# A change to a kernel

A Trainium2 kernel in raw Bass for eight cores. Each change is traced through the code before it is run; then its result is given, and at the end why.

## The reference

~~~python
import numpy as np
import jax
import jax.numpy as jnp
def _softmax(x, axis=-1):
    return jax.nn.softmax(x, axis=axis)
def _gelu(x):
    return jax.nn.gelu(x, approximate=True)
def _silu(x):
    return jax.nn.silu(x)
def _sigmoid(x):
    return jax.nn.sigmoid(x)
def _layernorm(x, axis=-1, eps=1e-5):
    m = jnp.mean(x, axis=axis, keepdims=True)
    v = jnp.var(x, axis=axis, keepdims=True)
    return (x - m) / jnp.sqrt(v + eps)
def _scatter_add(tgt, idx, src, axis=0):
    return tgt.at[idx].add(src)
def _segment_sum(src, seg, n):
    return jax.ops.segment_sum(src, seg, n)
kernel_name = 'mk_seq_preln_d1_jaxref_1024_676e24'
def setup_inputs(seed: int = 0):
    np.random.seed(seed)
    _w = jnp.asarray
    def _L0_attn_setup():
        import jax, jax.numpy as jnp
        import numpy as np
        key = jax.random.key(seed)
        k1, k2, k3 = jax.random.split(key, 3)
        B, S, D, N = (2, 2048, 1024, 16)
        H = D // N
        x = jax.random.normal(k1, (B, S, D), dtype=jnp.float32)
        W_qkv = jax.random.normal(k2, (N, D, 3 * H), dtype=jnp.float32) / np.sqrt(D).astype(np.float32)
        W_out = jax.random.normal(k3, (N, H, D), dtype=jnp.float32) / np.sqrt(D).astype(np.float32)
        return {'x': x, 'W_qkv': W_qkv, 'W_out': W_out}
    _L0_attn_in = _L0_attn_setup()
    def _L0_ffn_setup():
        import jax, jax.numpy as jnp
        import numpy as np
        B, S, D = (4, 2048, 1024)
        N_EXPERTS, EXPERT_SIZE = (16, 256)
        WIDTH = N_EXPERTS * EXPERT_SIZE
        key = jax.random.key(seed)
        k_x, k_w1, k_w2, k_g = jax.random.split(key, 4)
        x = jax.random.normal(k_x, (B, S, D), dtype=jnp.float32)
        w1 = jax.random.normal(k_w1, (D, WIDTH), dtype=jnp.float32) / np.sqrt(D).astype(np.float32)
        b1 = jnp.zeros((WIDTH,), dtype=jnp.float32)
        w2 = jax.random.normal(k_w2, (WIDTH, D), dtype=jnp.float32) / np.sqrt(WIDTH).astype(np.float32)
        b2 = jnp.zeros((D,), dtype=jnp.float32)
        return {'x': x, 'w1': w1, 'b1': b1, 'w2': w2, 'b2': b2}
    _L0_ffn_in = _L0_ffn_setup()
    _d = {
        "L0_attn_x": _L0_attn_in["x"],
        "L0_attn_W_qkv": _L0_attn_in["W_qkv"],
        "L0_attn_W_out": _L0_attn_in["W_out"],
        "L0_ffn_w1": _L0_ffn_in["w1"],
        "L0_ffn_b1": _L0_ffn_in["b1"],
        "L0_ffn_w2": _L0_ffn_in["w2"],
        "L0_ffn_b2": _L0_ffn_in["b2"],
    }
    _x0 = _d["L0_attn_x"]
    _d["L0_attn_x"] = jax.random.normal(jax.random.fold_in(jax.random.key(seed), 1), (8, 2048, 1024), dtype=_x0.dtype)
    del _x0
    return _d
def reference(L0_attn_x, L0_attn_W_qkv, L0_attn_W_out, L0_ffn_w1, L0_ffn_b1, L0_ffn_w2, L0_ffn_b2):
    def _L0_attn_ref(x, W_qkv, W_out):
        import jax, jax.numpy as jnp
        import numpy as np
        B, S, D = x.shape
        head_dim = W_qkv.shape[-1] // 3
        qkv = jnp.einsum('bsd,ndh->bnsh', x, W_qkv)
        q, k, v = jnp.split(qkv, 3, axis=-1)
        scale = jnp.asarray(1.0 / np.sqrt(head_dim), dtype=x.dtype)
        attn = jnp.einsum('bnqh,bnkh->bnqk', q, k) * scale
        mask = jnp.asarray(-10000000000.0, dtype=x.dtype) * (1.0 - jnp.tril(jnp.ones((S, S), dtype=x.dtype)))
        attn = jax.nn.softmax(attn + mask, axis=-1)
        out = jnp.einsum('bnqk,bnkh->bnqh', attn, v)
        out = out.reshape(B, -1, S)
        return jnp.einsum('bds,nhd->bsd', out, W_out)
    def _L0_ffn_ref(x, w1, b1, w2, b2):
        import jax, jax.numpy as jnp
        import numpy as np
        B, S, D = (4, 2048, 1024)
        N_EXPERTS, EXPERT_SIZE = (16, 256)
        WIDTH = N_EXPERTS * EXPERT_SIZE
        h = jax.nn.relu(jnp.einsum('bsd,dw->bsw', x, w1) + b1)
        return jnp.einsum('bsw,wd->bsd', h, w2) + b2
    x = L0_attn_x
    x = x + _L0_attn_ref(_layernorm(x, axis=-1), L0_attn_W_qkv, L0_attn_W_out)
    x = x + _L0_ffn_ref(_layernorm(x, axis=-1), L0_ffn_w1, L0_ffn_b1, L0_ffn_w2, L0_ffn_b2)
    return x
~~~

## The kernel

This version passes the check below.

~~~python
import numpy as np
from contextlib import ExitStack
import concourse.bass as bass
import concourse.mybir as mybir
from concourse.bass_utils import run_bass_kernel_spmd
F32 = mybir.dt.float32
BF16 = mybir.dt.bfloat16
AF = mybir.ActivationFunctionType
ALU = mybir.AluOpType
AP = bass.AP
S = 2048
D = 1024
NH = 16
HD = 64
NPAIR = NH // 2
TC = 16
DC = 8
W1N = 4096
NWW = 32
TF = 512
NG = S // TF
EPS = 1e-5
NEG = -1e10
STEPS = [(qb, j) for qb in range(4) for j in range(4 * qb + 4)]
NST = len(STEPS)
NSTEP = NPAIR * NST
NP = 8
NCAST, CAST = 16, 4
STATS0 = {270: (0, 0), 271: (1, 0), 272: (2, 0), 273: (3, 0),
          300: (0, 1), 301: (1, 1), 302: (2, 1), 303: (3, 1)}
PLAG = 2
ORDER = """
    ppfff - fffab ff
    pppppppp ff ffff ab ff pp pppp pppppppp
    ppfff ff fffa bfff ffp pfpppp pppp ppff pppp pp
    pppp ppffff
    ffff aff bfff ffpp fpppp pppp ppfpf pfff pppp fff
    ffpp pff pff pf f ppppppp
""".split()
ORDER_6 = """
    ppf fff fabff pp
    pppppp f ffff ab ff pp pp ppffppp
    ppppppp ff ff fafb ff fpppp ppfp ppp pppp pp
    ppp pppfpp
    - - ab ff pfp pfppfp pppp ppv vpp pppp
    vpppv vp pppv v vpp ppp
""".split()
ORDER_7 = """
    ppvvvvvvvv - ab fffppfpppp
    ppffff fffffa bfff pp pppp ppv vvv vvvv
    pppppp ppff fff fffa bfff ffpp ppfff pp pppp pp
    p pppppvpp
    ppp p v vab - ppvp pppv v pppppp ppv
    pvpp ppppp ppp - - ppppp
""".split()
ORDERS = [ORDER] * (NPAIR - 2) + [ORDER_6, ORDER_7]
assert all(len(o) == NST for o in ORDERS)
def pv_half(i):
    return 2 * (i // 4) + i % 2, i % 4 // 2
def in_order():
    num = {"p": -PLAG, "f": 0, "a": -1, "b": -1, "v": 0}
    end = {"p": 2 * NSTEP, "f": 64 * (NPAIR - 1), "a": 4 * NPAIR, "b": 4 * NPAIR, "v": 32}
    rows = []
    for n in range(NSTEP + 1):
        row = []
        for what in ORDERS[n // NST][n % NST].strip("-") if n < NSTEP else "p" * PLAG + "ab":
            if 0 <= num[what] < end[what]:
                row.append((what, num[what]))
            num[what] += 1
        rows.append(row)
    return rows
ITEMS = in_order()
FILLS = [(w, i // (16 if w == "f" else 8)) for row in ITEMS for w, i in row
         if w == "f" and i % 16 == 0 or w == "v" and i % 8 == 0]
FILL_BEFORE = dict(zip(FILLS[1:], FILLS))
LAST = [n for n in range(NSTEP) if STEPS[n % NST][1] == 4 * STEPS[n % NST][0] + 3]
def step_cols(n):
    pair, si = divmod(n, NST)
    qb, j = STEPS[si]
    qlo = max(128 * j, 512 * qb)
    return pair, qb, j, qlo, 512 * (qb + 1) - qlo, qlo - 512 * qb
def build_program():
    nc = bass.Bass("TRN2", target_bir_lowering=False)
    x_d = nc.dram_tensor("x", [S, D], F32, kind="ExternalInput")
    wqk_d = nc.dram_tensor("wqk", [NPAIR, 128, DC * 256], F32, kind="ExternalInput")
    wv_d = nc.dram_tensor("wv", [2, 128, DC * 512], F32, kind="ExternalInput")
    wout_d = nc.dram_tensor("wout", [NH, HD, D], F32, kind="ExternalInput")
    w1_d = nc.dram_tensor("w1", [D, W1N], F32, kind="ExternalInput")
    b1_d = nc.dram_tensor("b1", [128, NWW], F32, kind="ExternalInput")
    w2_d = nc.dram_tensor("w2", [W1N, D], F32, kind="ExternalInput")
    b2_d = nc.dram_tensor("b2", [1, D], F32, kind="ExternalInput")
    identf_d = nc.dram_tensor("identf", [128, 128], F32, kind="ExternalInput")
    maskd_d = nc.dram_tensor("maskd", [128, 290], F32, kind="ExternalInput")
    y_d = nc.dram_tensor("y", [S, D], F32, kind="ExternalOutput")
    w1b_d = nc.dram_tensor("w1b", [8, 128, DC * 512], BF16, kind="Internal")
    w2b_d = nc.dram_tensor("w2b", [128, NWW * D], BF16, kind="Internal")
    with ExitStack() as ctx:
        def sb(name, shape, dt):
            return ctx.enter_context(nc.sbuf_tensor(name, shape, dt))
        def sem(name):
            return ctx.enter_context(nc.semaphore(name))
        x_sb = sb("x_sb", [128, TC, D], F32)
        lnf_sb = sb("lnf_sb", [128, DC, S], BF16)
        wstage = sb("wstage", [128, 8, 1024], BF16)
        identb = sb("identb_sb", [128, 128], BF16)
        maskd = sb("maskd_sb", [128, 290], BF16)
        b1c_sb = sb("b1c_sb", [128, NWW], F32)
        with nc.sbuf_tensor("wqk0_sb", [128, DC * 256], BF16) as wqk0_sb:
            pass
        b2_sb = sb("b2_sb", [128, D], F32)
        wbq_sb = sb("wbq_sb", [128, 4 * NH * 4, 2], F32)
        lntm_sb = sb("lntm_sb", [128, 4, D], BF16)
        bst_sb = sb("bst_sb", [128, 2, 12], F32)
        bst0_sb = sb("bst0_sb", [128, 4, 18], F32)
        bag_sb = sb("bag_sb", [128, 16, 2], F32)
        rsd_sb = sb("rsd_sb", [128, 16, 2], F32)
        rec_sb = sb("rec_sb", [128, 8], F32)
        rw_sb = sb("rw_sb", [128, 8, 2], F32)
        cst_sb = sb("cst_sb", [128, 2], F32)
        actx = ExitStack()
        def asb(name, shape, dt):
            return actx.enter_context(nc.sbuf_tensor(name, shape, dt))
        v_all = asb("v_all", [128, TC, NPAIR, 132], BF16)
        qpair = asb("qpair", [128, 2, S], BF16)
        with nc.sbuf_tensor("k0_sb", [128, S], BF16):
            with nc.sbuf_tensor("wf_sb", [128, 3, 2048], F32) as wf_sb:
                pass
            with nc.sbuf_tensor("wout_sb", [128, DC, D], BF16) as wout_sb:
                pass
        kpair = asb("kpair", [128, 2, S], BF16)
        p_sb = asb("p_sb", [128, NP, 1024], BF16)
        obf_sb = asb("obf_sb", [128, 2, 8, 128], BF16)
        ones_sb = asb("ones_sb", [128, 128], BF16)
        wv7_sb = asb("wv7_sb", [128, DC, 128], BF16)
        wtmp_sb = asb("wtmp_sb", [128, 4 * NH * 4], F32)
        actx.close()
        w2hi_sb = sb("w2hi_sb", [128, 16, D], BF16)
        h1_sb = sb("h1_sb", [128, NWW, TF], BF16)
        lnf2_sb = sb("lnf2_sb", [128, 2, DC, TF], BF16)
        with nc.psum_tensor([128, 8, 1024], BF16) as arenab:
            pass
        arena = ctx.enter_context(nc.psum_tensor([128, 8, 512], F32))
        AR = 8 * 512
        def bankap(b, n=512, row0=0, rows=128):
            return AP(arena, row0 * AR + b * 512, [[AR, rows], [1, n]])
        def w2ap(ww, col):
            if ww < 16:
                return AP(lnf_sb, ww * D + col, [[16 * D, 128], [1, 512]])
            return AP(w2hi_sb, (ww - 16) * D + col, [[16 * D, 128], [1, 512]])
        def slotap(s, dims):
            return AP(wstage, s * 1024, [[8 * 1024, 128]] + dims)
        x_in = [sem(f"x_in{c}") for c in range(TC)]
        cst_in, mask_in, b1_in = sem("cst_in"), sem("mask_in"), sem("b1_in")
        wout_in = [sem(f"wout_in{i}") for i in range(4)]
        wv0_in = [sem(f"wv0_in{i}") for i in range(2)]
        wv1_in, wv7_in = sem("wv1_in"), sem("wv7_in")
        wqk0_in = sem("wqk0_in")
        wqk_in = [sem(f"wqk_in{i}") for i in range(4)]
        w1_cast, w2_cast = sem("w1_cast"), sem("w2_cast")
        w1b_in = [sem(f"w1b_in{i}") for i in range(2)]
        w2b_in = [sem(f"w2b_in{i}") for i in range(4)]
        b2_in, y_out = sem("b2_in"), sem("y_out")
        pe_wb, pe_tp, pe_v, pe_qk = sem("pe_wb"), sem("pe_tp"), sem("pe_v"), sem("pe_qk")
        pe_s, pe_fh, pe_f = sem("pe_s"), sem("pe_fh"), sem("pe_f")
        pe_pvh, pe_pv = sem("pe_pvh"), sem("pe_pv")
        pe_th, pe_t = sem("pe_th"), sem("pe_t")
        pe_vh, pe_vl = sem("pe_vh"), sem("pe_vl")
        pe_f1, pe_f2 = sem("pe_f1"), sem("pe_f2")
        act_qk, act_w = sem("act_qk"), sem("act_w")
        act_rstd, act_lnf, act_v = sem("act_rstd"), sem("act_lnf"), sem("act_v")
        act_p = sem("act_p")
        dve_init, dve_wb, dve_st = sem("dve_init"), sem("dve_wb"), sem("dve_st")
        dve_ln, dve_q, dve_w = sem("dve_ln"), sem("dve_q"), sem("dve_w")
        dve_k, dve_o, dve_t = sem("dve_k"), sem("dve_o"), sem("dve_t")
        dve_v = sem("dve_v")
        dve_h1, dve_y = sem("dve_h1"), sem("dve_y")
        pool_b2, pool_ones = sem("pool_b2"), sem("pool_ones")
        def at(ins, of, value):
            ins._wait_ge(of, value)
            return ins
        def sync(e):
            for c in range(TC):
                if c == 4:
                    e.dma_start(
                        wf_sb[:, 0, :], AP(wqk_d, 0, [[DC * 256, 128], [1, DC * 256]])
                    ).then_inc(wqk0_in, 16)
                    for i in range(2):
                        e.dma_start(
                            wf_sb[:, 1 + i, :], AP(wv_d, 2048 * i, [[DC * 512, 128], [1, 2048]])
                        ).then_inc(wv0_in[i], 16)
                e.dma_start(
                    x_sb[:, c, :], AP(x_d, c * 128 * D, [[D, 128], [1, D]])
                ).then_inc(x_in[c], 16)
            e.dma_start(b1c_sb[:, :], b1_d.ap()).then_inc(b1_in, 16)
            def w1_load(n):
                e.dma_start(
                    slotap(4 * (n % 2), [[1, DC * 512]]),
                    AP(w1b_d, (n % 8) * 128 * DC * 512, [[DC * 512, 128], [1, DC * 512]]),
                ).then_inc(w1b_in[n % 2], 16)
            e.wait_ge(w1_cast, 16 * 32)
            for n in range(2):
                e.wait_ge(pe_f, 24 + 4 * n)
                w1_load(n)
            e.wait_ge(w2_cast, 16 * 32)
            e.wait_ge(pe_vl, 4)
            for i in range(4):
                if i == 2:
                    e.wait_ge(pe_pv, NSTEP)
                buf = lnf_sb if i < 2 else w2hi_sb
                e.dma_start(
                    AP(buf, (i % 2) * 8 * D, [[16 * D, 128], [1, 8 * D]]),
                    AP(w2b_d, i * 8 * D, [[NWW * D, 128], [1, 8 * D]]),
                ).then_inc(w2b_in[i], 16)
            for g in range(NG):
                for n in range(8 * g + 2, min(8 * g + 10, 8 * NG)):
                    e.wait_ge(pe_f1, 4 * (n - 2) + 4)
                    w1_load(n)
                for i in range(8 * g, 8 * g + 8):
                    e.wait_ge(dve_y, i + 1)
                    e.dma_start(
                        AP(y_d, (i // 2) * 128 * D + 512 * (i % 2), [[D, 128], [1, 512]]),
                        x_sb[:, i // 2, 512 * (i % 2):512 * (i % 2) + 512],
                    ).then_inc(y_out, 16)
            e.wait_ge(b1_in, 16)
            for c in range(TC):
                e.wait_ge(x_in[c], 16)
            for i in range(4):
                e.wait_ge(w2b_in[i], 16)
            for i in range(2):
                e.wait_ge(w1b_in[i], 16 * 16)
            e.wait_ge(y_out, 16 * 8 * NG)
        def gpsimd(e):
            e.dma_start(identb[:, :], identf_d.ap()).then_inc(cst_in, 16)
            e.memset(
                AP(v_all, 64, [[TC * NPAIR * 132, 128], [66, TC * NPAIR * 2], [1, 1]]), 1.0
            ).then_inc(pool_ones)
            e.wait_ge(x_in[11], 16)
            e.dma_start(maskd[:, :], maskd_d.ap()).then_inc(mask_in, 16)
            e.dma_start(
                slotap(4, [[384, DC], [1, 384]]),
                AP(wv_d, 128 * DC * 512, [[DC * 512, 128], [512, DC], [1, 384]]),
            ).then_inc(wv1_in, 16)
            e.wait_ge(x_in[TC - 1], 16)
            e.wait_ge(dve_w, 1)
            e.wait_ge(act_w, 2)
            for k in range(4):
                e.dma_start(
                    wout_sb[:, 2 * k:2 * k + 2, :],
                    AP(wout_d, k * 256 * D, [[D, 128], [128 * D, 2], [1, D]]),
                ).then_inc(wout_in[k], 16)
            e.dma_start(
                wv7_sb[:, :, :],
                AP(wv_d, 128 * DC * 512 + 384, [[DC * 512, 128], [512, DC], [1, 128]]),
            ).then_inc(wv7_in, 16)
            for n in range(1, NPAIR):
                if n <= 4:
                    e.wait_ge(pe_v, TC if n <= 2 else 2 * TC)
                else:
                    e.wait_ge(pe_f, 4 * (n - 4))
                e.dma_start(
                    slotap(2 * ((n - 1) % 4), [[1, DC * 256]]),
                    AP(wqk_d, n * 128 * DC * 256, [[DC * 256, 128], [1, DC * 256]]),
                ).then_inc(wqk_in[(n - 1) % 4], 16)
                if n == 4:
                    e.dma_start(b2_sb[:, :], AP(b2_d, 0, [[0, 128], [1, D]])).then_inc(b2_in, 16)
                for i in range(NCAST * max(n - 4, 0), NCAST * max(n - 3, 0)):
                    e.wait_ge(pe_s, CAST * i + 1)
                    if i < 32:
                        k, q = divmod(i, 4)
                        e.dma_start(
                            AP(w1b_d, k * 128 * DC * 512 + 1024 * q,
                               [[DC * 512, 128], [512, 2], [1, 512]]),
                            AP(w1_d, 512 * k + 256 * q * W1N,
                               [[W1N, 128], [128 * W1N, 2], [1, 512]]),
                        ).then_inc(w1_cast, 16)
                    else:
                        e.dma_start(
                            AP(w2b_d, (i - 32) * D, [[NWW * D, 128], [1, D]]),
                            AP(w2_d, (i - 32) * 128 * D, [[D, 128], [1, D]]),
                        ).then_inc(w2_cast, 16)
            e.wait_ge(b2_in, 16)
            for c in range(TC):
                e.wait_ge(dve_ln, TC + 4 * (c // 4) + 4)
                e.tensor_add(x_sb[:, c, :], x_sb[:, c, :], b2_sb[:, :]).then_inc(pool_b2)
            e.wait_ge(cst_in, 16)
            e.wait_ge(mask_in, 16)
            e.wait_ge(w1_cast, 16 * 32)
            e.wait_ge(w2_cast, 16 * 32)
            for i in range(4):
                e.wait_ge(wout_in[i], 16)
            e.wait_ge(wv1_in, 16)
            e.wait_ge(wv7_in, 16)
            for i in range(4):
                e.wait_ge(wqk_in[i], 32 if i < 3 else 16)
        def tensor(e):
            def transposes(buf, bank):
                for dc in range(DC):
                    mm = e.transpose(
                        AP(arenab, bank * 1024 + dc * 128, [[2 * AR, 128], [1, 128]]),
                        lntm_sb[:, buf, dc * 128:(dc + 1) * 128], identb[:, :])
                mm.then_inc(pe_tp)
            def ln1_transposes(c):
                e.wait_ge(dve_ln, c + 1)
                if c >= 2:
                    e.wait_ge(act_lnf, c - 1)
                transposes(c % 4, c % 2)
            def v_half(u):
                h, c = divmod(u, TC)
                if u == TC:
                    e.wait_ge(wv1_in, 16)
                if h == 0:
                    e.wait_ge(act_lnf, c + 1)
                for dc in range(DC):
                    if u == 0 and dc % 4 == 0:
                        e.wait_ge(act_w, dc // 4 + 1)
                    cols = 384 if h else 512
                    mm = e.matmul(
                        bankap(2 + u % 4, cols),
                        lnf_sb[:, dc, c * 128:(c + 1) * 128],
                        AP(wstage, 4 * h * 1024 + dc * cols, [[8 * 1024, 128], [1, cols]]),
                        start=(dc == 0), stop=(dc == DC - 1),
                        skip_group_check=True)
                    if dc == 0 and u >= 4:
                        at(mm, act_v, u - 3)
                mm.then_inc(pe_v)
            def qk_first(m):
                ch, dc = divmod(m, DC)
                g, isk = ch // 2, ch % 2
                if m == 0:
                    e.wait_ge(dve_w, 1)
                if dc == 0:
                    e.wait_ge(act_lnf, 4 * g + 4)
                if dc == 0 and ch >= 2:
                    e.wait_ge(act_qk, ch - 1)
                mm = e.matmul(
                    bankap(6 + isk),
                    wqk0_sb[:, dc * 256 + isk * 128:dc * 256 + isk * 128 + 128],
                    lnf_sb[:, dc, g * 512:(g + 1) * 512],
                    start=(dc == 0), stop=(dc == DC - 1), skip_group_check=True)
                if dc == DC - 1:
                    mm.then_inc(pe_qk)
            def qk(pair, m):
                g, u = divmod(m, 16)
                turn, dc = u // 8, u % 8
                done = 4 * (pair - 1) + g
                if m == 0:
                    e.wait_ge(wqk_in[(pair - 1) % 4], 16 * ((pair - 1) // 4 + 1))
                if u == 0 and done == 0:
                    e.wait_ge(act_qk, 8)
                for isk in range(2):
                    r = 64 * (isk ^ turn)
                    mm = e.matmul(
                        bankap(6 + isk),
                        AP(wstage, r * 8192 + ((pair - 1) % 4) * 2048 + dc * 256 + isk * 128,
                           [[8 * 1024, 64], [1, 128]]),
                        lnf_sb[r:r + 64, dc, g * 512:(g + 1) * 512],
                        start=(u == 0), stop=(u == 15), skip_group_check=True)
                    if u == 0 and done > 0:
                        fill_bank(mm, isk, ("f", done))
                    if u == 8 and isk == 0:
                        at(mm, pe_fh, done + 1)
                if u == 7:
                    mm.then_inc(pe_fh)
                if u == 15:
                    mm.then_inc(pe_f)
            def fill_bank(mm, bank, fill):
                what, i = FILL_BEFORE[fill]
                if what == "v":
                    at(mm, dve_v, i + 1)
                else:
                    at(mm, dve_k if bank else dve_q, i + 1)
            def v_last(m):
                i, q = divmod(m, 8)
                turn, half = q // 4, q % 4 // 2
                if m == 0:
                    e.wait_ge(wv7_in, 16)
                for dc in range(4 * (q % 2), 4 * (q % 2) + 4):
                    for b in range(2):
                        r, c = 64 * (b ^ turn), 4 * i + 2 * b + half
                        mm = e.matmul(
                            AP(arena, (6 + b) * 512 + 128 * half, [[AR, 128], [1, 128]]),
                            lnf_sb[r:r + 64, dc, c * 128:(c + 1) * 128],
                            wv7_sb[r:r + 64, dc, :],
                            start=(q == 0 and dc == 0), stop=(turn == 1 and dc == DC - 1),
                            skip_group_check=True)
                        if q == 0 and dc == 0:
                            fill_bank(mm, b, ("v", i))
                        elif q == 4 and dc == 0 and b == 0:
                            at(mm, pe_vh, i + 1)
                if q == 3:
                    mm.then_inc(pe_vh)
                if q == 7:
                    mm.then_inc(pe_vl)
            def score(n):
                pair, qb, j, qlo, w, off = step_cols(n)
                pr, bank = pair % 2, 2 * (n % 2)
                if j == 0 and pair == 0:
                    e.wait_ge(act_qk, 2 * qb + 2)
                elif j == 0:
                    e.wait_ge(dve_q, 4 * (pair - 1) + qb + 1)
                    e.wait_ge(dve_k, 4 * (pair - 1) + qb + 1)
                for h in range(2):
                    mm = e.matmul(
                        AP(arena, (bank + h) * 512 + off, [[AR, 128], [1, w]]),
                        kpair[h * 64:(h + 1) * 64, pr, j * 128:(j + 1) * 128],
                        qpair[h * 64:(h + 1) * 64, pr, qlo:qlo + w],
                        start=True, stop=True, skip_group_check=True)
                    if h == 0 and n >= 2:
                        at(mm, act_p, n - 1)
                if qlo == 128 * j:
                    if n == 0:
                        e.wait_ge(mask_in, 16)
                    for i in range(2):
                        for h in range(2):
                            mm = e.matmul(
                                AP(arena, (bank + h) * 512 + off + 64 * i, [[AR, 128], [1, 64]]),
                                maskd[h * 64:(h + 1) * 64, 128 * i:128 * i + 128],
                                identb[h * 64:(h + 1) * 64, h * 64:(h + 1) * 64],
                                start=False, stop=True, skip_group_check=True)
                mm.then_inc(pe_s)
            def pv(half):
                n, k = pv_half(half)
                pair, qb, j, _, _, off = step_cols(n)
                turn = k ^ (n // 2 & 1)
                if k == 0 and j == 0 and n > 0:
                    e.wait_ge(dve_t, 4 * pair + qb)
                if k == 0 and j == 4 * qb and pair == NPAIR - 1:
                    e.wait_ge(dve_v, qb + 1)
                for i in range(off // 128, 4):
                    for h in range(2):
                        r = 64 * (h ^ turn)
                        mm = e.matmul(
                            AP(arena, (4 + h) * 512 + 128 * i, [[AR, 128], [1, 65]]),
                            AP(p_sb, r * NP * 1024 + (n % NP) * 1024 + h * 512 + 128 * i - off,
                               [[NP * 1024, 64], [1, 128]]),
                            v_all[r:r + 64, j, pair, 66 * h:66 * h + 65],
                            start=(j == 0 and k == 0 and i == 0),
                            stop=(j == 4 * qb + i and k == 1), skip_group_check=True)
                        if h == 0 and i == off // 128 and k == 0:
                            at(mm, act_p, n + 1)
                        elif h == 0 and i == off // 128 and n % 2 == 0:
                            at(mm, pe_pvh, n + 2)
                mm.then_inc(pe_pv if k else pe_pvh)
            def o_tokens(ep, turn):
                for i in range(4):
                    for h in range(2):
                        r = 64 * (h ^ turn)
                        mm = e.matmul(
                            AP(arena, (4 + h) * 512 + 64 * i + r // 2, [[AR, 128], [1, 32]]),
                            obf_sb[r:r + 64, ep % 2, 4 * h + i, :],
                            maskd[r:r + 64, 256:288],
                            start=(turn == 0 and i == 0), stop=True, skip_group_check=True)
                        if h == 0 and i == 0 and turn == 0:
                            at(mm, dve_o, ep + 1)
                        elif h == 0 and i == 0:
                            at(mm, pe_th, ep + 1)
                mm.then_inc(pe_t if turn else pe_th)
            e.wait_ge(cst_in, 16)
            for c in range(4):
                ln1_transposes(c)
            for m in range(16):
                qk_first(m)
            for u in range(3):
                v_half(u)
            for c in range(4, TC, 2):
                ln1_transposes(c)
                ln1_transposes(c + 1)
                v_half(c - 1)
                v_half(c)
                if c % 4 == 2:
                    for m in range(4 * (c - 2), 4 * (c - 2) + 16):
                        qk_first(m)
            v_half(TC - 1)
            e.wait_ge(dve_init, 1)
            for c in range(TC):
                if c == 12:
                    e.wait_ge(act_lnf, TC)
                    for kc in range(DC):
                        if kc % 2 == 0:
                            e.wait_ge(wout_in[kc // 2], 16)
                        for h in range(2):
                            mm = e.matmul(
                                bankap(h), ones_sb[:, 0:128],
                                wout_sb[:, kc, h * 512:(h + 1) * 512],
                                start=(kc == 0), stop=(kc == DC - 1), skip_group_check=True)
                    mm.then_inc(pe_wb)
                if c == TC - 1:
                    e.wait_ge(dve_wb, 1)
                    score(0)
                v_half(TC + c)
            e.wait_ge(act_v, 2 * TC - 2)
            score(1)
            e.wait_ge(act_v, 2 * TC)
            e.wait_ge(pool_ones, 1)
            for n in range(NSTEP + 1):
                if n + 2 < NSTEP:
                    score(n + 2)
                for what, i in ITEMS[n]:
                    if what == "p":
                        pv(i)
                    elif what == "f":
                        qk(1 + i // 64, i % 64)
                    elif what == "v":
                        v_last(i)
                    else:
                        o_tokens(i, 0 if what == "a" else 1)
            for t in range(4):
                e.wait_ge(dve_ln, TC + t + 1)
                transposes(t, (6, 7, 2, 3)[t])
            for g in range(NG):
                e.wait_ge(act_lnf, TC + 4 * g + 4)
                for ww in range(NWW):
                    n = NWW * g + ww
                    if ww % 4 == 0:
                        e.wait_ge(w1b_in[(n // 4) % 2], 16 * (n // 8 + 1))
                    for dc in range(DC):
                        mm = e.matmul(
                            bankap(ww % 4, TF),
                            AP(wstage, 4 * ((n // 4) % 2) * 1024 + dc * 512 + (ww % 4) * 128,
                               [[8 * 1024, 128], [1, 128]]),
                            lnf2_sb[:, g % 2, dc, :],
                            start=(dc == 0), stop=(dc == DC - 1), skip_group_check=True)
                        if dc == 0 and n >= 4:
                            at(mm, dve_h1, n - 3)
                    mm.then_inc(pe_f1)
                    if g + 1 < NG and ww in (16, 18, 20, 22):
                        t = (ww - 16) // 2
                        if g == 0 and t == 0:
                            e.wait_ge(dve_t, 4 * NPAIR)
                        e.wait_ge(dve_ln, TC + 4 * (g + 1) + t + 1)
                        if t >= 2:
                            e.wait_ge(act_lnf, TC + 4 * (g + 1) + t - 1)
                        transposes(t, 4 + t % 2)
                for i in range(8 * g, 8 * g + 8):
                    c2, dh = (i // 2) % 4, i % 2
                    for ww in range(NWW):
                        if i == 0 and ww % 8 == 0:
                            e.wait_ge(w2b_in[ww // 8], 16)
                        if i == 8 * g and ww >= 28:
                            e.wait_ge(dve_h1, NWW * g + ww + 1)
                        mm = e.matmul(
                            bankap(6 + dh), h1_sb[:, ww, 128 * c2:128 * c2 + 128],
                            w2ap(ww, 512 * dh),
                            start=(ww == 0), stop=(ww == NWW - 1), skip_group_check=True)
                        if ww == 0 and i >= 2:
                            at(mm, dve_y, i - 1)
                    mm.then_inc(pe_f2)
        def scalar(e):
            def rstd(k, i0, n, st):
                at(e.activation(
                    AP(rsd_sb, i0 * 2, [[32, 128], [2, n]]),
                    AP(bag_sb, i0 * 2 + 1, [[32, 128], [2, n]]),
                    AF.Ln, bias=cst_sb[:, 0:1]), dve_st, st)
                e.drain()
                e.activation(
                    AP(rsd_sb, i0 * 2 + 1, [[32, 128], [2, n]]),
                    AP(rsd_sb, i0 * 2, [[32, 128], [2, n]]),
                    AF.Exp, scale=-0.5).then_inc(act_rstd)
            def lnf_evict(idx, dst, bank):
                at(e.activation(
                    dst, AP(arenab, bank * 1024, [[2 * AR, 128], [128, 8], [1, 128]]),
                    AF.Identity), pe_tp, idx + 1).then_inc(act_lnf)
            def ln1_evict(c):
                lnf_evict(c, lnf_sb[:, :, c * 128:c * 128 + 128], c % 2)
            def v_evict(u):
                h, c = divmod(u, TC)
                at(e.activation(
                    AP(v_all, c * NPAIR * 132 + 4 * h * 132,
                       [[TC * NPAIR * 132, 128], [132, 4 - h], [66, 2], [1, HD]]),
                    AP(arena, (2 + u % 4) * 512, [[AR, 128], [128, 4 - h], [64, 2], [1, HD]]),
                    AF.Identity), pe_v, u + 1).then_inc(act_v)
            def qk_evict(ch):
                dst = kpair if ch % 2 else qpair
                g = ch // 2
                e.wait_ge(pe_qk, ch + 1)
                e.activation(
                    dst[:, 0, g * 512:(g + 1) * 512], bankap(6 + ch % 2), AF.Identity
                ).then_inc(act_qk)
            e.wait_ge(dve_init, 2)
            e.activation(cst_sb[:, 1:2], cst_sb[:, 0:1], AF.Ln)
            rstd(0, 0, 2, 2)
            rstd(1, 2, 2, 4)
            for c in range(4):
                ln1_evict(c)
            for i in range(2):
                at(e.activation(
                    slotap(2 * i, [[1, 2048]]), wf_sb[:, 1 + i, :], AF.Identity
                ), wv0_in[i], 16).then_inc(act_w)
            rstd(2, 4, 2, 6)
            qk_evict(0)
            qk_evict(1)
            for u in range(3):
                v_evict(u)
            for c in range(4, TC, 2):
                ln1_evict(c)
                ln1_evict(c + 1)
                v_evict(c - 1)
                if c + 2 < TC:
                    rstd(c // 2 + 1, c + 2, 2, c + 4)
                v_evict(c)
                if c % 4 == 2:
                    qk_evict((c - 2) // 2)
                    qk_evict((c - 2) // 2 + 1)
            v_evict(TC - 1)
            for c in range(TC):
                v_evict(TC + c)
            for n in range(NSTEP):
                _, _, _, _, w, off = step_cols(n)
                if n >= NP:
                    e.wait_ge(pe_pv, n - NP + 1)
                at(e.activation(
                    AP(p_sb, (n % NP) * 1024, [[NP * 1024, 128], [512, 2], [1, w]]),
                    AP(arena, 2 * (n % 2) * 512 + off, [[AR, 128], [512, 2], [1, w]]),
                    AF.Exp, scale=0.125), pe_s, n + 1).then_inc(act_p)
            for g in range(NG):
                rstd(8 + g, 4 * (g % 2), 4, TC + 4 * g + 4)
                for t in range(4):
                    lnf_evict(
                        TC + 4 * g + t, lnf2_sb[:, g % 2, :, t * 128:t * 128 + 128],
                        (6, 7, 2, 3)[t] if g == 0 else 4 + t % 2)
        def vector(e):
            def stats(src, idx):
                pb = idx % 2
                e.drain()
                e.bn_stats(bst_sb[:, pb, 0:6], x_sb[:, src, 0:512])
                e.bn_stats(bst_sb[:, pb, 6:12], x_sb[:, src, 512:1024])
                e.drain()
                e.bn_aggr(bag_sb[:, idx, :], bst_sb[:, pb, :]).then_inc(dve_st)
            def normalize(k, src, idx, buf, used):
                if used > 0:
                    e.wait_ge(pe_tp, used)
                e.drain()
                at(e.tensor_scalar(
                    lntm_sb[:, buf, :], x_sb[:, src, :],
                    bag_sb[:, idx, 0:1], rsd_sb[:, idx, 1:2],
                    op0=ALU.subtract, op1=ALU.mult), act_rstd, k + 1).then_inc(dve_ln)
            def qk_evict(i):
                pair, g = i // 4 + 1, i % 4
                at(e.tensor_copy(
                    qpair[:, pair % 2, g * 512:(g + 1) * 512], bankap(6)
                ), pe_f, i + 1).then_inc(dve_q)
                e.tensor_copy(
                    kpair[:, pair % 2, g * 512:(g + 1) * 512], bankap(7)
                ).then_inc(dve_k)
            def v_evict(i):
                for b in range(2):
                    cp = e.tensor_copy(
                        AP(v_all, ((4 * i + 2 * b) * NPAIR + NPAIR - 1) * 132,
                           [[TC * NPAIR * 132, 128], [NPAIR * 132, 2], [66, 2], [1, HD]]),
                        AP(arena, (6 + b) * 512, [[AR, 128], [128, 2], [64, 2], [1, HD]]))
                    if b == 0:
                        at(cp, pe_vl, i + 1)
                cp.then_inc(dve_v)
            def o_scale(ep):
                pair, qb = divmod(ep, 4)
                at(e.reciprocal(
                    rec_sb[:, :], AP(arena, 4 * 512 + 64, [[AR, 128], [128, 8]])
                ), pe_pv, LAST[ep] + 1)
                e.drain()
                e.tensor_mul(
                    rw_sb[:, :, :], AP(rec_sb, 0, [[8, 128], [1, 8], [0, 2]]),
                    AP(wbq_sb, qb * 128 + pair * 16, [[512, 128], [2, 8], [1, 2]]))
                e.drain()
                e.tensor_mul(
                    AP(obf_sb, (ep % 2) * 1024, [[2048, 128], [128, 8], [64, 2], [1, 64]]),
                    AP(arena, 4 * 512, [[AR, 128], [128, 8], [0, 2], [1, 64]]),
                    AP(rw_sb, 0, [[16, 128], [2, 8], [1, 2], [0, 64]])).then_inc(dve_o)
            def o_add(ep, c0, nc_):
                pair, qb = divmod(ep, 4)
                xs = AP(x_sb, c0 * D + 128 * pair + 16 * qb,
                        [[TC * D, 128], [D, nc_], [64, 2], [1, 16]])
                return at(e.tensor_add(
                    xs, xs, AP(arena, 4 * 512 + c0, [[AR, 128], [1, nc_], [512, 2], [16, 16]])
                ), pe_t, ep + 1)
            def stats0(t, part):
                lo, hi = ((0, 512), (512, 896), (896, D))[part]
                e.bn_stats(bst0_sb[:, t, 6 * part:6 * part + 6], x_sb[:, t, lo:hi])
            e.memset(ones_sb[:, :], 1.0).then_inc(dve_init)
            e.memset(cst_sb[:, 0:1], EPS).then_inc(dve_init)
            for c in range(4):
                e.wait_ge(x_in[c], 16)
                stats(c, c)
            for c in range(4):
                normalize(c // 2, c, c, c, 0)
            at(e.tensor_copy(wqk0_sb[:, :], wf_sb[:, 0, :]), wqk0_in, 16).then_inc(dve_w)
            for i in range(2, 8):
                for c in (2 * i, 2 * i + 1):
                    e.wait_ge(x_in[c], 16)
                    stats(c, c)
                for c in (2 * i, 2 * i + 1):
                    normalize(i, c, c, c % 4, c - 3)
            e.wait_ge(pe_wb, 1)
            for i in range(4):
                cp = e.tensor_copy(
                    AP(wtmp_sb, i * 32 * 256, [[256, 32], [4, NH], [64, 4], [1, 4]]),
                    AP(arena, i * 32 * AR + i, [[AR, 32], [64, NH], [16, 4], [4, 4]]))
            cp.then_inc(dve_wb)
            e.wait_ge(mask_in, 16)
            e.drain()
            e.tensor_mul(
                wbq_sb[:, :, :], AP(wtmp_sb, 0, [[256, 128], [1, 256], [0, 2]]),
                AP(maskd, 288, [[290, 128], [0, 256], [1, 2]]))
            for n in range(NSTEP + 1):
                for what, i in ITEMS[n]:
                    if what == "p" and i % 4 == 3 and pv_half(i)[0] in LAST:
                        o_scale(LAST.index(pv_half(i)[0]))
                    elif what == "f" and i % 16 == 15:
                        qk_evict(i // 16)
                    elif what == "v" and i % 8 == 7:
                        v_evict(i // 8)
                    elif what == "b" and i < 4 * NPAIR - 1:
                        o_add(i, 0, TC).then_inc(dve_t)
                if n in STATS0:
                    stats0(*STATS0[n])
            o_add(4 * NPAIR - 1, 0, 4)
            e.drain()
            for t in range(4):
                stats0(t, 2)
            e.drain()
            for t in range(4):
                e.bn_aggr(bag_sb[:, t, :], bst0_sb[:, t, :]).then_inc(dve_st)
            o_add(4 * NPAIR - 1, 4, TC - 4).then_inc(dve_t)
            for t in range(4):
                normalize(8, t, t, t, TC)
            e.wait_ge(b1_in, 16)
            for g in range(NG):
                i0 = 4 * ((g + 1) % 2)
                for ww in range(NWW):
                    at(e.tensor_scalar(
                        h1_sb[:, ww, :], bankap(ww % 4, TF), b1c_sb[:, ww:ww + 1], 0.0,
                        op0=ALU.add, op1=ALU.max), pe_f1, NWW * g + ww + 1).then_inc(dve_h1)
                    if g + 1 < NG:
                        if ww in (1, 3, 5, 7):
                            t = ww // 2
                            stats(4 * (g + 1) + t, i0 + t)
                        if ww in (11, 12, 13, 14):
                            t = ww - 11
                            normalize(9 + g, 4 * (g + 1) + t, i0 + t, t, TC + 4 * g + 4)
                for i in range(8 * g, 8 * g + 8):
                    c, dh = i // 2, i % 2
                    if dh == 0:
                        e.wait_ge(pool_b2, c + 1)
                    at(e.tensor_add(
                        x_sb[:, c, 512 * dh:512 * dh + 512], bankap(6 + dh),
                        x_sb[:, c, 512 * dh:512 * dh + 512]), pe_f2, i + 1).then_inc(dve_y)
        with nc.Block() as block:
            block.sync(sync)
            block.gpsimd(gpsimd)
            block.tensor(tensor)
            block.vector(vector)
            block.scalar(scalar)
    return nc
def kernel(L0_attn_x, L0_attn_W_qkv, L0_attn_W_out, L0_ffn_w1, L0_ffn_b1,
           L0_ffn_w2, L0_ffn_b2):
    x = np.ascontiguousarray(np.asarray(L0_attn_x, dtype=np.float32))
    wqkv = np.ascontiguousarray(np.asarray(L0_attn_W_qkv, dtype=np.float32))
    wqk = np.ascontiguousarray(
        wqkv[:, :, :128].reshape(NPAIR, 2, DC, 128, 2, HD).transpose(0, 3, 2, 4, 1, 5)
    ).reshape(NPAIR, 128, DC * 256)
    wv = np.ascontiguousarray(
        wqkv[:, :, 128:].reshape(2, NH // 2, DC, 128, HD).transpose(0, 3, 2, 1, 4)
    ).reshape(2, 128, DC * 512)
    wout = np.ascontiguousarray(np.asarray(L0_attn_W_out, dtype=np.float32))
    w1 = np.ascontiguousarray(np.asarray(L0_ffn_w1, dtype=np.float32))
    b1 = np.ascontiguousarray(np.asarray(L0_ffn_b1, dtype=np.float32).reshape(NWW, 128).T)
    w2 = np.ascontiguousarray(np.asarray(L0_ffn_w2, dtype=np.float32))
    b2 = np.ascontiguousarray(np.asarray(L0_ffn_b2, dtype=np.float32)).reshape(1, -1)
    identf = np.eye(128, dtype=np.float32)
    maskd = np.triu(np.full((128, 128), NEG, dtype=np.float32), 1).reshape(2, 64, 128)
    maskd = np.concatenate([np.concatenate([maskd[0], maskd[1]], axis=1)] * 2, axis=0)
    q = np.arange(128)
    pick = (q[:, None] % 64 // 2 == np.arange(32)).astype(np.float32)
    rem = (q[:, None] % 2 == np.arange(2)).astype(np.float32)
    maskd = np.ascontiguousarray(np.concatenate([maskd, pick, rem], axis=1))
    nc = build_program()
    in_maps = []
    for b in range(8):
        in_maps.append({
            "x": np.ascontiguousarray(x[b]),
            "wqk": wqk, "wv": wv, "wout": wout, "w1": w1, "b1": b1,
            "w2": w2, "b2": b2, "identf": identf, "maskd": maskd,
        })
    res = run_bass_kernel_spmd(nc, in_maps, core_ids=list(range(8)))
    out = np.stack([np.asarray(r["y"]) for r in res.results], axis=0)
    return out
~~~

## The check

Each version is built for the chip and then run in the instruction-level simulator with its race detector on. The run must end, and the outputs must be finite and agree with the reference within bounds. A version can fail by a data race, a semaphore race, a deadlock, NaN or inf, wrong values, a read of memory that it has not written, or a refusal by the build. The simulator fills memory that was never written with NaN and refuses most reads of bytes that still belong to an earlier tile.

## Change 1, to the kernel above

~~~diff
--- before.py
+++ after.py
@@ -20,7 +20,6 @@
 TF = 512
 NG = S // TF
 EPS = 1e-5
-NEG = -1e10
 STEPS = [(qb, j) for qb in range(4) for j in range(4 * qb + 4)]
 NST = len(STEPS)
 NSTEP = NPAIR * NST
@@ -73,6 +72,7 @@
 FILLS = [(w, i // (16 if w == "f" else 8)) for row in ITEMS for w, i in row
          if w == "f" and i % 16 == 0 or w == "v" and i % 8 == 0]
 FILL_BEFORE = dict(zip(FILLS[1:], FILLS))
+DIAG = [si for si in range(NST) if STEPS[si][1] >= 4 * STEPS[si][0]]
 LAST = [n for n in range(NSTEP) if STEPS[n % NST][1] == 4 * STEPS[n % NST][0] + 3]
 def step_cols(n):
     pair, si = divmod(n, NST)
@@ -90,7 +90,7 @@
     w2_d = nc.dram_tensor("w2", [W1N, D], F32, kind="ExternalInput")
     b2_d = nc.dram_tensor("b2", [1, D], F32, kind="ExternalInput")
     identf_d = nc.dram_tensor("identf", [128, 128], F32, kind="ExternalInput")
-    maskd_d = nc.dram_tensor("maskd", [128, 290], F32, kind="ExternalInput")
+    maskd_d = nc.dram_tensor("maskd", [128, 162], F32, kind="ExternalInput")
     y_d = nc.dram_tensor("y", [S, D], F32, kind="ExternalOutput")
     w1b_d = nc.dram_tensor("w1b", [8, 128, DC * 512], BF16, kind="Internal")
     w2b_d = nc.dram_tensor("w2b", [128, NWW * D], BF16, kind="Internal")
@@ -103,7 +103,7 @@
         lnf_sb = sb("lnf_sb", [128, DC, S], BF16)
         wstage = sb("wstage", [128, 8, 1024], BF16)
         identb = sb("identb_sb", [128, 128], BF16)
-        maskd = sb("maskd_sb", [128, 290], BF16)
+        maskd = sb("maskd_sb", [128, 162], BF16)
         b1c_sb = sb("b1c_sb", [128, NWW], F32)
         with nc.sbuf_tensor("wqk0_sb", [128, DC * 256], BF16) as wqk0_sb:
             pass
@@ -172,7 +172,7 @@
         dve_init, dve_wb, dve_st = sem("dve_init"), sem("dve_wb"), sem("dve_st")
         dve_ln, dve_q, dve_w = sem("dve_ln"), sem("dve_q"), sem("dve_w")
         dve_k, dve_o, dve_t = sem("dve_k"), sem("dve_o"), sem("dve_t")
-        dve_v = sem("dve_v")
+        dve_v, dve_p = sem("dve_v"), sem("dve_p")
         dve_h1, dve_y = sem("dve_h1"), sem("dve_y")
         pool_b2, pool_ones = sem("pool_b2"), sem("pool_ones")
         def at(ins, of, value):
@@ -407,16 +407,6 @@
                         start=True, stop=True, skip_group_check=True)
                     if h == 0 and n >= 2:
                         at(mm, act_p, n - 1)
-                if qlo == 128 * j:
-                    if n == 0:
-                        e.wait_ge(mask_in, 16)
-                    for i in range(2):
-                        for h in range(2):
-                            mm = e.matmul(
-                                AP(arena, (bank + h) * 512 + off + 64 * i, [[AR, 128], [1, 64]]),
-                                maskd[h * 64:(h + 1) * 64, 128 * i:128 * i + 128],
-                                identb[h * 64:(h + 1) * 64, h * 64:(h + 1) * 64],
-                                start=False, stop=True, skip_group_check=True)
                 mm.then_inc(pe_s)
             def pv(half):
                 n, k = pv_half(half)
@@ -436,7 +426,9 @@
                             v_all[r:r + 64, j, pair, 66 * h:66 * h + 65],
                             start=(j == 0 and k == 0 and i == 0),
                             stop=(j == 4 * qb + i and k == 1), skip_group_check=True)
-                        if h == 0 and i == off // 128 and k == 0:
+                        if h == 0 and i == off // 128 and k == 0 and j >= 4 * qb:
+                            at(mm, dve_p, DIAG.index(n % NST) + 16 * pair + 1)
+                        elif h == 0 and i == off // 128 and k == 0:
                             at(mm, act_p, n + 1)
                         elif h == 0 and i == off // 128 and n % 2 == 0:
                             at(mm, pe_pvh, n + 2)
@@ -448,7 +440,7 @@
                         mm = e.matmul(
                             AP(arena, (4 + h) * 512 + 64 * i + r // 2, [[AR, 128], [1, 32]]),
                             obf_sb[r:r + 64, ep % 2, 4 * h + i, :],
-                            maskd[r:r + 64, 256:288],
+                            maskd[r:r + 64, 128:160],
                             start=(turn == 0 and i == 0), stop=True, skip_group_check=True)
                         if h == 0 and i == 0 and turn == 0:
                             at(mm, dve_o, ep + 1)
@@ -651,6 +643,11 @@
                     if b == 0:
                         at(cp, pe_vl, i + 1)
                 cp.then_inc(dve_v)
+            def mask(n):
+                ps = AP(p_sb, (n % NP) * 1024, [[NP * 1024, 128], [512, 2], [1, 128]])
+                at(e.tensor_tensor(
+                    ps, ps, AP(maskd, 0, [[162, 128], [0, 2], [1, 128]]), op=ALU.min
+                ), act_p, n + 1).then_inc(dve_p)
             def o_scale(ep):
                 pair, qb = divmod(ep, 4)
                 at(e.reciprocal(
@@ -699,8 +696,10 @@
             e.drain()
             e.tensor_mul(
                 wbq_sb[:, :, :], AP(wtmp_sb, 0, [[256, 128], [1, 256], [0, 2]]),
-                AP(maskd, 288, [[290, 128], [0, 256], [1, 2]]))
+                AP(maskd, 160, [[162, 128], [0, 256], [1, 2]]))
             for n in range(NSTEP + 1):
+                if n % NST in DIAG:
+                    mask(n)
                 for what, i in ITEMS[n]:
                     if what == "p" and i % 4 == 3 and pv_half(i)[0] in LAST:
                         o_scale(LAST.index(pv_half(i)[0]))
@@ -766,8 +765,7 @@
     w2 = np.ascontiguousarray(np.asarray(L0_ffn_w2, dtype=np.float32))
     b2 = np.ascontiguousarray(np.asarray(L0_ffn_b2, dtype=np.float32)).reshape(1, -1)
     identf = np.eye(128, dtype=np.float32)
-    maskd = np.triu(np.full((128, 128), NEG, dtype=np.float32), 1).reshape(2, 64, 128)
-    maskd = np.concatenate([np.concatenate([maskd[0], maskd[1]], axis=1)] * 2, axis=0)
+    maskd = np.triu(np.full((128, 128), np.inf, dtype=np.float32))
     q = np.arange(128)
     pick = (q[:, None] % 64 // 2 == np.arange(32)).astype(np.float32)
     rem = (q[:, None] % 2 == np.arange(2)).astype(np.float32)
~~~

### Trace

1. The hunks, in order.
- `NEG` goes and `DIAG` comes: the in-pair indices with `j >= 4*qb`.
- `maskd` in DRAM and SBUF narrows from 290 to 162 columns.
- Semaphore `dve_p` is new.
- `score` loses its four mask matmuls and the PE wait on `mask_in`.
- `pv` waits on `dve_p` instead of `act_p` for diagonal steps with k = 0.
- `o_tokens` reads `maskd` columns 128:160.
- DVE gains `mask(n)`, an in-place `min` on `p_sb`, called at the top of each trip of the item loop with `n % NST in DIAG`.
- The `wbq_sb` multiply reads `maskd` from column 160 with row 162.
- The host builds `maskd` as `np.triu` of inf.

2. Layout of `maskd`. The host concatenates 128 triangle columns, 32 of `pick` and 2 of `rem`, which is 162. `maskd[r:r + 64, 128:160]` is therefore `pick`, and offset 160 with row step 162 is `rem`. The sizes agree with both declarations.

3. Values. Scores have k tokens on partitions (stationary `kpair`, tokens 128j..) and q tokens along the free axis. A pair is allowed where q >= k, the upper triangle with its diagonal. There the table holds inf and `min(p, inf)` is p; below it holds 0 and `min(p, 0)` is 0, since exp is never negative. `np.triu` selects rather than multiplies, so no NaN arises. Could inf spread? Only `mask` reads columns 0..127, and its result is finite. For a diagonal step `qlo = 128*j`, and ACT writes `p_sb` from column 0 of each 512-wide half, so the first 128 columns are the diagonal block, which matches the pattern `[512, 2], [1, 128]`.

4. Legality and first write. `tensor_tensor` has three SBUF operands, all starting at partition 0, so the two inputs share a quadrant. All are bf16 in dense runs, inside slots `(n % 8) * 1024`. `maskd` is written by the gpsimd DMA. DVE executes `e.wait_ge(mask_in, 16)` before `wbq_sb` and so before the loop.

5. The removed PE wait on `mask_in`. Does PE still read `maskd` safely? The only PE reader left is `o_tokens`, whose first matmul waits `dve_o, ep + 1`. That increment comes from DVE after its own `mask_in` wait, so the read is ordered.

6. Hazards on `p_sb`. `mask(n)` waits `act_p, n + 1`, after ACT's write of step n. `pv` of a diagonal step waits `DIAG.index(n % NST) + 16 * pair + 1` on its first matmul. NST is 4 + 8 + 12 + 16 = 40, and DIAG is 0..3, 8..11, 20..23, 36..39: 16 entries. Step 0 waits 1, step 23 of pair 0 waits 12, and step 319 waits 15 + 112 + 1 = 128. Increments follow n on one in-order DVE queue, so each value names its step. The k = 1 half comes after its k = 0 half on PE. ACT's reuse of the slot at n + 8 waits `pe_pv`, after the `pv` that waited for the mask. No unordered access is found here.

7. PSUM. Each score is now one `start=True` matmul per bank, banks 0..3, and `mm.then_inc(pe_s)` sits on the h = 1 matmul. The Trainium skill's TensorE page states that matmuls complete in program order, so this also covers h = 0.

8. Can `pv` wait for a mask that DVE issues only after an item needing later PE work? Masks stand at trip n; `pv` may stand earlier. In `ORDER` the counts of p minus the lag of 2 give: trip 4 handles halves 0..7 (steps 0..3); trip 11 ends at half 21 (step 11, k = 0); trip 22 handles halves 42..45, and half 45 is step 23, one trip ahead. DVE in trip 22 runs `mask(22)` and no item: half 43 is step 21, not in LAST. It then reaches `mask(23)`, whose score was issued at trip 21. No cycle arises. Trip 39 ends at half 77 (step 39), and `mask(39)` opens that trip.

9. The two other orders. `ORDER_6` reaches steps 0, 1 at trip 3, step 11 at trip 12, step 23 at trip 23 and step 39 at trip 39. `ORDER_7` reaches step 3 at trip 3, step 11 at trip 12, step 23 at trip 24 and step 39 at trip 39. No diagonal step runs ahead of its mask, so these close.

10. Bounds of the new call. The loop is `for n in range(NSTEP + 1):` with `if n % NST in DIAG: mask(n)`. NSTEP is 8 * 40 = 320, so the last trip has n = 320. The extra trip exists for the trailing `"p" * PLAG + "ab"`. Is the call guarded there? 320 % 40 = 0, and 0 is in DIAG since `STEPS[0]` is (0, 0). The call is `mask(320)`, with `at(..., act_p, 321)`.

11. Who increments `act_p`? Only the exp in `scalar`, in `for n in range(NSTEP):`, once for each n = 0..319. The final value is 320. Nothing else names `act_p` in an increment, so 321 is never reached.

12. What stands behind it. On DVE, after `mask(320)`, come the last `o_scale` (ep 31, whose half 639 is in row 320), `o_add(31, ...)`, the FFN statistics and `normalize(8, ...)`. PE runs its last two `pv` halves, then `o_tokens(31, 0)` waits `dve_o, 32`, never met. ACT stops at `rstd(8, ...)` on `dve_st`, gpsimd on `dve_ln`, sync on `pe_f1`. Every engine halts.

13. Weighing. The data flow, table, counts and ordering of 320 real steps hold. The inf in the table stays inside an operand, a small possibility of another failure. The 129th mask, on the trip beyond the last step, waits for a value that its semaphore never attains, on every schedule. The forecast is a hang at the end of attention.

Verdict before the run: it deadlocks (chance of passing: 3 in 100).

### Result

The version produced NaN or inf.

~~~text
NonfiniteError: maskd has 8256 nonfinite elements, 39.81481481481482%
~~~

## Trying a fix

The message names the host input `maskd`. `np.triu(np.full((128, 128), np.inf, ...))` keeps 128 * 129 / 2 = 8256 infinities; the concatenated array holds 128 * 162 = 20736 elements, and 8256 / 20736 is 39.81481481481482%. The change swapped finite `NEG` for inf, and the finite check refuses the array itself, whatever `ALU.min` would make of it. The table needs a finite ceiling, above every exponential and representable in bf16: 1e30 keeps the `min` scheme intact. `pick` and `rem` hold only 0 and 1. A separate fault stands behind it, as steps 10 and 11 found: n = NSTEP = 320 gives `mask(320)`, which waits for `act_p` 321 while ACT gives 320. That call needs a bound; the extra trip must stay for its items.

~~~diff
--- before.py
+++ after.py
@@ -699,5 +699,5 @@
                 AP(maskd, 160, [[162, 128], [0, 256], [1, 2]]))
             for n in range(NSTEP + 1):
-                if n % NST in DIAG:
+                if n < NSTEP and n % NST in DIAG:
                     mask(n)
                 for what, i in ITEMS[n]:
@@ -766,5 +766,5 @@
     b2 = np.ascontiguousarray(np.asarray(L0_ffn_b2, dtype=np.float32)).reshape(1, -1)
     identf = np.eye(128, dtype=np.float32)
-    maskd = np.triu(np.full((128, 128), np.inf, dtype=np.float32))
+    maskd = np.triu(np.full((128, 128), 1e30, dtype=np.float32))
     q = np.arange(128)
     pick = (q[:, None] % 64 // 2 == np.arange(32)).astype(np.float32)
~~~

Every element of `maskd` becomes finite, and 1e30 lies far above the exponentials of these scaled scores, so `min` passes allowed values and zeroes the rest. The bound leaves 128 masks, matching the largest `dve_p` wait, 128. Only step 23 under `ORDER` is read a trip early, and no DVE item stands between. The slot waits of `exp` are met by earlier trips. The remaining risk is an ordering that hand counting missed. Chance of passing: 90 in 100.

The patched version passed the check.

The run confirms the patch, though not on a chip: the finite table cures the fault for the check. The inf and the hang were mended together, so the run proves neither hunk alone; the need for `n < NSTEP` rests on the count in steps 10 and 11. No order is added, and the in-place `min` with all 128 real masks stays.

## Why change 1 failed

The rule that decides is in the check: inf fails, and here it failed in a constant input, whatever the kernel would compute from it. Before the change the table held the finite `NEG` and zeros, so every element passed.

`min(p, 1e30)` gives p for every exponential here, just as `min(p, inf)` would, so the new value satisfies the check rather than mending arithmetic. By that arithmetic the inf itself would not harm a chip (not run).

The second fault has its own rule: a wait for a count above the total of all increments is never met. Before the change nothing but `ITEMS[n]` used the extra trip, and it waits only for work that exists.

On a chip. Only the checker objects to this; by the code and the pages no harm to the result on a chip follows (not run).

The trace in hindsight. Step 3 stopped short: it closed the inf with "Only `mask` reads columns 0..127, and its result is finite", assuming that only computed results are inspected. The check's text says the outputs must be finite and lists NaN or inf as failures without limiting that to outputs. The infinities of the `np.triu` line could have been counted before the run.

Step 13 then ranked the hang first and called the inf "a small possibility". Order of meeting alone speaks against that: `maskd` is an input, loaded into SBUF early by gpsimd, while `mask(320)` comes only after all 320 steps.

Steps 10 and 11 hold on recount: 320 % 40 = 0 is in `DIAG`, and ACT's exp loop increments `act_p` 320 times. That hang is real in the printed code, but the first run did not report it. The patched version passed with the extra call bounded, which agrees with the counts in steps 6, 8 and 9.

To carry over. When a change puts inf in a constant table, check whether the checker inspects inputs and intermediates as well as outputs, even if the arithmetic would keep every result finite. Rank such a fault by when the table is first touched, ahead of faults late in the run.
